# A change to a kernel

A Trainium2 kernel in raw Bass for eight cores. Each change is traced through the code before it is run; then its result is given, and at the end why.

## The inputs

From the reference program:

~~~python
kernel_name = 'mk_prb_d1_jaxref_2048_abe282'
def setup_inputs(seed: int = 0):
    np.random.seed(seed)
    _w = jnp.asarray
    def _L0_attn_setup():
        import jax, jax.numpy as jnp
        import numpy as np
        E, H, KVH, D = (2048, 16, 4, 128)
        HG, R, SYM, VAN = (12, 32, 4, 4)
        BASE = 10000
        EPS = 1e-06
        def _rms_norm(x, w):
            return x * jax.lax.rsqrt(jnp.mean(x * x, axis=-1, keepdims=True) + EPS) * w
        def _rotate_half(x):
            x1, x2 = jnp.split(x, 2, axis=-1)
            return jnp.concatenate([-x2, x1], axis=-1)
        def _rope(q, k):
            S = q.shape[2]
            inv_freq = 1.0 / BASE ** (jnp.arange(0, D, 2, dtype=jnp.float32) / D)
            t = jnp.arange(S, dtype=jnp.float32)
            freqs = jnp.outer(t, inv_freq)
            emb = jnp.concatenate([freqs, freqs], axis=-1)
            cos = jnp.cos(emb)[None, None].astype(q.dtype)
            sin = jnp.sin(emb)[None, None].astype(q.dtype)
            return (q * cos + _rotate_half(q) * sin, k * cos + _rotate_half(k) * sin)
        key = jax.random.key(seed)
        ks = jax.random.split(key, 9)
        B, S = (1, 2048)
        std = 0.02
        return {'x': jax.random.normal(ks[0], (B, S, E), jnp.float32), 'Wq': jax.random.normal(ks[1], (E, E), jnp.float32) * std, 'Wk': jax.random.normal(ks[2], (KVH * D, E), jnp.float32) * std, 'Wv': jax.random.normal(ks[3], (KVH * D, E), jnp.float32) * std, 'Wo': jax.random.normal(ks[4], (E, E), jnp.float32) * std, 'q_norm_w': jnp.ones((D,), jnp.float32), 'k_norm_w': jnp.ones((D,), jnp.float32), 'Wrq': jax.random.normal(ks[5], (HG * R, E), jnp.float32) * 0.01, 'Wrk': jax.random.normal(ks[6], (HG * R, E), jnp.float32) * 0.01, 'graph_scale': jax.random.normal(ks[7], (HG,), jnp.float32) * 0.1}
    _L0_attn_in = _L0_attn_setup()
    def _L0_ffn_setup():
        import jax, jax.numpy as jnp
        import numpy as np
        key = jax.random.key(seed)
        k1, k2, k3, k4, k5 = jax.random.split(key, 5)
        B, L, H, N = (2, 2048, 2048, 8192)
        x = jax.random.normal(k1, (B, L, H), dtype=jnp.float32)
        W0 = jax.random.normal(k2, (N, H), dtype=jnp.float32) * (1.0 / np.sqrt(H))
        bias0 = jax.random.normal(k3, (N,), dtype=jnp.float32) * 0.02
        W1 = jax.random.normal(k4, (H, N), dtype=jnp.float32) * (1.0 / np.sqrt(N))
        bias1 = jax.random.normal(k5, (H,), dtype=jnp.float32) * 0.02
        return {'x': x, 'W0': W0, 'bias0': bias0, 'W1': W1, 'bias1': bias1}
    _L0_ffn_in = _L0_ffn_setup()
    _d = {
        "L0_attn_x": _L0_attn_in["x"],
        "L0_attn_Wq": _L0_attn_in["Wq"],
        "L0_attn_Wk": _L0_attn_in["Wk"],
        "L0_attn_Wv": _L0_attn_in["Wv"],
        "L0_attn_Wo": _L0_attn_in["Wo"],
        "L0_attn_q_norm_w": _L0_attn_in["q_norm_w"],
        "L0_attn_k_norm_w": _L0_attn_in["k_norm_w"],
        "L0_attn_Wrq": _L0_attn_in["Wrq"],
        "L0_attn_Wrk": _L0_attn_in["Wrk"],
        "L0_attn_graph_scale": _L0_attn_in["graph_scale"],
        "L0_ffn_W0": _L0_ffn_in["W0"],
        "L0_ffn_bias0": _L0_ffn_in["bias0"],
        "L0_ffn_W1": _L0_ffn_in["W1"],
        "L0_ffn_bias1": _L0_ffn_in["bias1"],
    }
    _x0 = _d["L0_attn_x"]
    _d["L0_attn_x"] = jax.random.normal(jax.random.fold_in(jax.random.key(seed), 1), (8, 2048, 2048), dtype=_x0.dtype)
    del _x0
    return _d
~~~

## The kernel

This version passes the check below. Parts that the changes do not touch are left out, as marked.

~~~python
import contextlib
import numpy as np
import ml_dtypes
import concourse.bass as bass
import concourse.mybir as mybir
from concourse.bass_utils import run_bass_kernel_spmd
F32 = mybir.dt.float32
BF16 = mybir.dt.bfloat16
AF = mybir.ActivationFunctionType
ALU = mybir.AluOpType
AX = mybir.AxisListType
BFD = ml_dtypes.bfloat16
E = 2048
H = 16
KVH = 4
D = 128
HG = 12
SYM = 4
NEC = 16
WBS = 4
CBS = 8
LAG = 3
O_LAG = 17
INV_SQRT_D = float(1.0 / np.sqrt(np.float32(128.0)))
C_NEGC, C_EPSLN, C_EPSRMS, C_INV_E, C_INV_D, C_HALF, C_ZERO, C_ONE, C_NEGH, C_NEG1 = range(10)
class Use:
    def __init__(self, slot, load, released_by):
        self.slot = slot
        self.load = load
        self.released_by = released_by
def weight_plan(NN):
    load, held, done = [0] * (WBS + 3), [None] * (WBS + 3), {}
    plan = {}
    def use(key, slot):
        load[slot] += 1
        before = held[slot]
        done[key[0]] = done.get(key[0], 0) + 1
        held[slot] = (key[0], done[key[0]])
        plan[key] = Use(slot, 16 * load[slot], before)
# ... lines 40 to 55 left out
def build(S):
    NT = S // 128
    NSC = S // 512
    nc = bass.Bass("TRN2", target_bir_lowering=False)
    d_x = nc.dram_tensor("x", [S, E], F32, kind="ExternalInput").ap()
    d_xT = nc.dram_tensor("xT", [E, S], F32, kind="ExternalInput").ap()
    d_wq = nc.dram_tensor("wq", [H, 128, NEC, 128], F32, kind="ExternalInput").ap()
    d_wk = nc.dram_tensor("wk", [KVH, 128, NEC, 128], F32, kind="ExternalInput").ap()
    d_wv = nc.dram_tensor("wv", [128, 4, 4, 512], F32, kind="ExternalInput").ap()
    d_wrq = nc.dram_tensor("wrq", [3, 128, NEC, 128], F32, kind="ExternalInput").ap()
    d_wrk = nc.dram_tensor("wrk", [3, 128, NEC, 128], F32, kind="ExternalInput").ap()
    d_wo = nc.dram_tensor("wo", [16, 128, NEC, 128], F32, kind="ExternalInput").ap()
    d_w0 = nc.dram_tensor("w0", [64, 128, NEC, 128], F32, kind="ExternalInput").ap()
    d_w1 = nc.dram_tensor("w1", [16, 128, 64, 128], F32, kind="ExternalInput").ap()
    d_qnw = nc.dram_tensor("qnw", [128, 1], F32, kind="ExternalInput").ap()
    d_knw = nc.dram_tensor("knw", [128, 1], F32, kind="ExternalInput").ap()
    d_cos = nc.dram_tensor("costab", [128, S], F32, kind="ExternalInput").ap()
    d_sin = nc.dram_tensor("sintab", [128, S], F32, kind="ExternalInput").ap()
    d_rotm = nc.dram_tensor("rotm", [128, 128], BF16, kind="ExternalInput").ap()
    d_ident = nc.dram_tensor("ident", [128, 128], BF16, kind="ExternalInput").ap()
    d_mask = nc.dram_tensor("maskbuf", [128, 128], BF16, kind="ExternalInput").ap()
    d_gs = nc.dram_tensor("gs2", [128, 3], F32, kind="ExternalInput").ap()
    d_hm = nc.dram_tensor("headmask", [128, 4], F32, kind="ExternalInput").ap()
    d_b0 = nc.dram_tensor("b0r", [128, 64], F32, kind="ExternalInput").ap()
    d_b1 = nc.dram_tensor("b1r", [128, 16], F32, kind="ExternalInput").ap()
    d_cst = nc.dram_tensor("cst", [128, 10], F32, kind="ExternalInput").ap()
    d_onesm = nc.dram_tensor("onesm", [128, 128], BF16, kind="ExternalInput").ap()
    d_y1sp = nc.dram_tensor("y1sp", [E, S], BF16, kind="Internal").ap()
    d_xsp = nc.dram_tensor("xsp", [2, 128, NEC * 512], BF16, kind="Internal").ap()
    d_out = nc.dram_tensor("outT", [E, S], F32, kind="ExternalOutput").ap()
    NN = NSC * H
    KT_O = 0
    V_O = KT_O + 4 * S
    RSQ_O = V_O + NT * 512
    RSK_O = RSQ_O + 3 * S
    QT_O = RSK_O + 3 * S
    AT_O = QT_O + 4 * 512
    P_O = AT_O + 2 * 16 * 512
    WB_O = P_O + 4 * 2048
    TK_O = WB_O + WBS * 2048
    ARENA = 64 * 1024
    XS_O = V_O
    KQSQ_O = P_O
    KRAW_O = P_O + 3 * 512
    KT1_O = P_O + 6 * 512
    KT2_O = P_O + 9 * 512
    KLN_O = P_O + 10 * 512
    KRS_O = P_O + 12 * 512
    plan = weight_plan(NN)
    cx = contextlib.ExitStack()
    EC = cx.enter_context
    xnT = EC(nc.sbuf_tensor("xnT", [128, NEC * S], BF16))
    ar = EC(nc.sbuf_tensor("ar", [128, ARENA], BF16))
    xst = ar[:, XS_O:XS_O + 2 * 4096].bitcast(F32)
    tmp = EC(nc.sbuf_tensor("tmp", [128, 6 * 1024], BF16))
# ... lines 111 to 119 left out
    qln = tmp[:, 2048:3072].bitcast(F32)
    qrs = tmp[:, 3072:4096].bitcast(F32)
    y1s = [tmp[:, 4096 + i * 512:4096 + (i + 1) * 512] for i in range(4)]
    krs = ar[:, KRS_O:KRS_O + 2048].bitcast(F32)
    klnb = ar[:, KLN_O:KLN_O + 1024].bitcast(F32)
    cstS = EC(nc.sbuf_tensor("cstS", [128, 10], F32))
    qnwS = EC(nc.sbuf_tensor("qnwS", [128, 2], F32))
    knwS = EC(nc.sbuf_tensor("knwS", [128, 1], F32))
    hmS = EC(nc.sbuf_tensor("hmS", [128, 4], F32))
    gsS = EC(nc.sbuf_tensor("gsS", [128, 4], F32))
    b0S = EC(nc.sbuf_tensor("b0S", [128, 64], F32))
    b1S = EC(nc.sbuf_tensor("b1S", [128, 16], F32))
    lnS = EC(nc.sbuf_tensor("lnS", [128, 16], F32))
    rotmS = EC(nc.sbuf_tensor("rotmS", [128, 128], BF16))
    identS = EC(nc.sbuf_tensor("identS", [128, 128], BF16))
    onesmS = EC(nc.sbuf_tensor("onesmS", [128, 128], BF16))
    maskS = EC(nc.sbuf_tensor("maskS", [128, 128], BF16))
    statS = EC(nc.sbuf_tensor("statS", [128, 128], F32))
    scb = [EC(nc.psum_tensor("sc%d" % i, [128, 1024], F32)) for i in range(2)]
    ps = [scb[i // 2][:, i % 2 * 512:(i % 2 + 1) * 512] for i in range(4)]
    ps += [EC(nc.psum_tensor("ps%d" % i, [128, 512], F32))[:, :] for i in range(4, 8)]
    trb = [ps[i].bitcast(BF16) for i in (6, 7)]
    def sem(name):
        return EC(nc.semaphore(name))
# ... lines 144 to 161 left out
    s_xev = [sem("xn_first_half_evicted"), sem("xn_second_half_evicted")]
    s_gs = sem("gshalf_done")
    s_qw = sem("q_weight_scaled")
    s_kr = sem("kr_group_matmuls_done")
# ... lines 166 to 172 left out
    s_kt2 = sem("k_sin_product_done")
    s_rev = sem("r_evicted")
    s_vmm = sem("v_matmuls_done")
    s_vev = sem("v_evicted")
    s_qmm = sem("q_matmuls_done")
    s_qsq = sem("q_squares_done")
    s_dmm = sem("q_sumsq_matmul_done")
    s_qln = sem("q_log_done")
    s_qrs = sem("q_rms_factor_done")
    s_qraw = sem("q_scaled")
    s_qt1 = sem("q_cos_product_done")
    s_rot = sem("q_rot_matmul_done")
    s_qt2 = sem("q_sin_product_done")
    s_qT = sem("q_rope_done")
    s_kT = sem("k_rope_done")
    s_z = sem("head_rows_ready")
    s_sc = sem("score_piece_done")
    s_mall = sem("row_max_ready")
    s_max = sem("negated_max_ready")
    s_d = sem("max_step_ready")
    s_exp = sem("exp_done")
    s_w = sem("piece_weights_done")
    s_scl = sem("row_scaled")
    s_ptr = sem("p_batches_transposed")
    s_pev = sem("p_batches_evicted")
    s_av = sem("av_matmuls_done")
# ... lines 199 to 211 left out
    LN_SLOT = {0: 0, 2: 1, 4: 2, 6: 3}
    def xn(ec, t):
        return (t // 512) * NEC * 512 + ec * 512 + t % 512
    def slot_at(slot):
        return WB_O + slot * 2048 if slot < WBS else AT_O + (12288, 8192, 10240)[slot - WBS]
    def tab_at(i):
        return TK_O + i % 2 * 1024
    def pieces(u):
        out = []
        for r in range(2):
            L = 128 * (u // 32 * 4 + u % 2 * 2 + r + 1)
            if L <= 1024:
                out.append((r, 0, L))
            else:
                m = 512 if L <= 1280 else 1024
                out += [(r, 0, m), (r, m, L)]
        return out
    first_piece = [0]
    for u in range(2 * NN):
        first_piece.append(first_piece[-1] + len(pieces(u)))
    def row_len(u, r):
        return 128 * (u // 32 * 4 + u % 2 * 2 + r + 1)
    def p_at(u, r):
        if u < 32:
            return P_O + u % 4 * 1024 + r * 512
        if u < 64:
            return P_O + u % 4 * 2048 + r * 1024
        return u % 4 // 2 * 4096 + r * 2048 + (8192 if u % 2 else P_O)
    def p_in(u):
        return xnT if u >= 64 and u % 2 else ar
    def p_freed(u):
        if u >= 68 or 4 <= u < 32 or 36 <= u < 64:
            return u - 4
        return {32: 29, 33: 31, 64: 61, 66: 63}.get(u)
    def pt_of(v):
        w = row_len(v, 1) * 2 - 128
        if v < 32:
            o = P_O + 4096 + v % 4 * 1024
            return ar[:, o:o + w]
        o = v % 4 * 2048 if v < 64 else v % 2 * 4096
        return xnT[:, o:o + w]
    def pt_freed(v):
        if v >= 64:
            return {64: 62, 65: 64}.get(v, v - 1)
        return v - 3 if v % 32 >= 4 else 0
    def batches(v):
        return (row_len(v, 1) // 128 + 3) // 4
# ... lines 259 to 261 left out
    def by_vector(v, b):
        return v >= 64 and b == 1
    def batch_out(v, b):
        pt = pt_of(v)
        x, y = b * 1024, min(b * 1024 + 1024, row_len(v, 1) * 2 - 128)
        return pt[:, x:y], trb[1][:, 0:y - x]
    def stat(u, i, n=1, step=1):
        o = u % 4 * 32 + i
        return statS[:, o:o + n * step:step]
    def v_bank(tt):
        return ps[tt % 4] if tt < 4 else ps[6]
    def z_at(i):
        return (AT_O + 14336 if i < 16 else WB_O + 6144) + i % 4 * 512
    def z_head(i):
        return i // 16 * H + (i % 16 // 2 if i % 16 < 2 * SYM else i % 16 - SYM)
    def z_first(n):
        return n // H * 16 + (n % H * 2 if n % H < SYM else n % H + SYM)
    def o_bank(o):
        return ps[6] if o < 48 else ps[5 + o % 2]
    def wb(u, i):
        return ar[:, slot_at(u.slot) + i * 128:slot_at(u.slot) + (i + 1) * 128]
    def cring(n):
        return xnT[:, (n + 4) % CBS * 2048:((n + 4) % CBS + 1) * 2048]
    def released(u):
        stage, n = u.released_by
        if stage == "k":
            return s_kr, 30 + n
        if stage == "r":
            return s_kr, 35 + n
        if stage == "v":
            return s_vmm, 16
        return {"q": s_qmm, "o": s_omm}[stage], n
    def xn_half(t, half):
        o = t // 4 * NEC * 512 + half * 8 * 512
        return xnT[:, o:o + 8 * 512].rearrange("p (e t) -> p e t", t=512)[:, :, t % 4 * 128:t % 4 * 128 + 128]
    def ln_at(t):
        return t % 2 * 8
    def ffn_done(n):
        p, r = n // 128, n % 128
        if r < 64:
            return s_w0mm, 2 * (64 * p + r + 1)
        return s_w1blk, 64 * p + r - 63
    def sync_program(e):
        for t in range(NT):
            if t >= 2:
                e.wait_ge(s_norm, t - 1)
            e.dma_start(xst[:, t % 2 * 2048:(t % 2 + 1) * 2048],
                        d_x[t * 128:(t + 1) * 128, :]).then_inc(s_feed[t % 2], 16)
        for half in range(2):
            e.wait_ge(s_xev[half], NT)
        for c in range(2):
            e.dma_start(d_xsp[c, :, :], xnT[:, c * NEC * 512:(c + 1) * NEC * 512]).then_inc(s_xsp, 16)
        def out_tile(n):
            p, eoc, c = n // 32, n % 32 // 2, n % 2
            c += 2 * (1 - p)
            return slice(eoc * 128, (eoc + 1) * 128), slice(c * 512, (c + 1) * 512)
        def store(n):
            r, k = out_tile(n)
            e.wait_ge(s_f2, n + 1)
            e.dma_start(d_out[r, k], fst[:, 512 + n % 2 * 512:1024 + n % 2 * 512]).then_inc(s_out[n % 2], 16)
        e.wait_ge(s_y1ev, 64)
        for i in range(4):
# ... lines 324 to 340 left out
    def vector_program(e):
        step = 0
        def normalise(t):
# ... lines 344 to 346 left out
            if t >= 2:
                e.wait_ge(s_norm, t - 1)
            e.reduce_sum(lnS[:, a:a + 1], xs, axis=AX.X).then_inc(s_sum, 1)
            e.wait_ge(s_sum, t + 1)
            e.wait_ge(s_sq, t + 1)
            e.tensor_scalar(lnS[:, a + 2:a + 4], lnS[:, a:a + 2], 1.0 / 2048.0, None,
                            ALU.mult).then_inc(s_mom, 1)
            e.wait_ge(s_mom, t + 1)
            e.scalar_tensor_tensor(lnS[:, a + 4:a + 5], lnS[:, a + 2:a + 3], lnS[:, a + 2:a + 3],
                                   lnS[:, a + 3:a + 4], ALU.mult, ALU.subtract).then_inc(s_var, 1)
            e.wait_ge(s_rs, t + 1)
            if t >= 2:
                e.wait_ge(s_xtr, 2 * t - 2)
            e.tensor_scalar(xnr[t % 2], xs, lnS[:, a + 2:a + 3], lnS[:, a + 6:a + 7],
                            ALU.subtract, ALU.mult).then_inc(s_norm, 1)
        def evict_xn(t):
            e.wait_ge(s_xtr, 2 * t + 2)
            e.tensor_copy(xn_half(t, 1), trb[1].rearrange("p (e t) -> p e t", t=128)).then_inc(s_xev[1], 1)
        for t in range(4):
            normalise(t)
            if t:
                evict_xn(t - 1)
        evict_xn(3)
        e.wait_ge(s_const, 160)
        e.tensor_scalar(gsS[:, 3:4], gsS[:, 0:1], 0.5, None, ALU.mult).then_inc(s_gs, 1)
        e.tensor_scalar(qnwS[:, 1:2], qnwS[:, 0:1], INV_SQRT_D, None, ALU.mult).then_inc(s_qw, 1)
        for c in range(NSC):
            for s in range(10):
                if c < NSC - 1 and s in LN_SLOT:
                    normalise(4 * (c + 1) + LN_SLOT[s])
                if c < NSC - 1 and s - 3 in LN_SLOT:
                    evict_xn(4 * (c + 1) + LN_SLOT[s - 3])
                if 2 <= s <= 5:
                    k = s - 2
# ... lines 381 to 384 left out
                    if n >= 3:
                        e.wait_ge(s_krot, n - 2)
                        e.wait_ge(s_kt1, n - 2)
                    e.scalar_tensor_tensor(ar[:, raw:raw + 512], ps[(10 * c + k) % 4][:, :], knwS[:, 0:1],
                                           krs[:, n % 2 * 512:(n % 2 + 1) * 512],
                                           ALU.mult, ALU.mult).then_inc(s_kraw, 1)
                    e.wait_ge(s_kraw, n + 1)
                    if k == 0:
# ... lines 393 to 395 left out
                    e.tensor_tensor(ar[:, t1:t1 + 512], ar[:, raw:raw + 512],
                                    ar[:, tab_at(c):tab_at(c) + 512], ALU.mult).then_inc(s_kt1, 1)
                if 4 <= s <= 7:
                    k = s - 4
# ... lines 400 to 404 left out
                    e.tensor_tensor(ar[:, KT2_O:KT2_O + 512], ps[5],
                                    ar[:, tab_at(c) + 512:tab_at(c) + 1024],
                                    ALU.mult).then_inc(s_kt2, 1)
                    e.wait_ge(s_kt2, n + 1)
                    e.wait_ge(s_kt1, n + 1)
# ... lines 410 to 412 left out
        def scale_q(n):
            i = 4 + n // 16
            e.wait_ge(s_qrs, n + 1)
            if n:
                e.wait_ge(s_rot, n)
                e.wait_ge(s_qt1, n)
            e.scalar_tensor_tensor(qraw, ps[6], qnwS[:, 1:2], qrs, ALU.mult, ALU.mult).then_inc(s_qraw, 1)
            e.wait_ge(s_qraw, n + 1)
            if n % 16 == 0:
                e.wait_ge(s_tab[i % 2], 32 * (i // 2 + 1))
            if n:
                e.wait_ge(s_qT, n)
            e.tensor_tensor(qt1, qraw, ar[:, tab_at(i):tab_at(i) + 512], ALU.mult).then_inc(s_qt1, 1)
        def rotate_q(n):
            i = 4 + n // 16
            qo = QT_O + n % 4 * 512
            e.wait_ge(s_rot, n + 1)
            if n:
                e.wait_ge(s_qT, n)
            e.tensor_tensor(qt2, ps[5], ar[:, tab_at(i) + 512:tab_at(i) + 1024], ALU.mult).then_inc(s_qt2, 1)
            e.wait_ge(s_qt2, n + 1)
            e.wait_ge(s_qt1, n + 1)
            e.tensor_tensor(ar[:, qo:qo + 512], qt1, qt2, ALU.add).then_inc(s_qT, 1)
        def tiny(ins):
            nonlocal step
            ins.then_inc(s_dve, 1)
            step += 1
            e.wait_ge(s_dve, step)
# ... lines 441 to 453 left out
        def scale_row(u, r):
            L, p, t = row_len(u, r), p_at(u, r), p_in(u)
            m = pieces(u)[2 * r][2] if u >= 64 else L
            if m < L:
                e.tensor_scalar(t[:, p + m:p + L], t[:, p + m:p + L], stat(u, 27 + 2 * r), None, ALU.mult)
            e.tensor_scalar(t[:, p:p + m], t[:, p:p + m], stat(u, 26 + 2 * r), None, ALU.mult).then_inc(s_scl, 1)
        def evict_p(v, b):
            e.wait_ge(s_ptr, first_batch[v] + b + 1)
            if b == 1 and pt_freed(v):
                e.wait_ge(s_av, pt_freed(v))
            to, bank = batch_out(v, b)
            e.tensor_copy(to, bank).then_inc(s_pev, 1)
        e.wait_ge(s_qw, 1)
        scale_q(0)
# ... lines 468 to 470 left out
        for u in range(2 * NN):
# ... lines 472 to 475 left out
            for k, (r, a, b) in enumerate(cut):
                e.wait_ge(s_sc, pc + 1)
                e.tensor_reduce(stat(u, 2 * r + (a > 0)), scb[pc % 2][:, 0:b - a], axis=AX.X, op=ALU.max,
                                negate=True).then_inc(s_max, 1)
# ... lines 480 to 510 left out
        for n in range(64):
# ... lines 512 to 518 left out
            e.wait_ge(s_y1l[par], 16 * (n // 2 + 1))
            e.scalar_tensor_tensor(fst[:, 0:512], ps[4 + n % 4][:, :], b1S[:, eoc:eoc + 1],
                                   y1l[:, par * 512:(par + 1) * 512], ALU.add, ALU.add).then_inc(s_f1, 1)
            e.wait_ge(s_f1, n + 1)
# ... lines 523 to 528 left out
    def scalar_program(e):
# ... lines 530 to 536 left out
            e.activation(sqd, xst[:, f % 2 * 2048:(f % 2 + 1) * 2048], AF.Square,
                         accum_out=lnS[:, a + 1:a + 2]).then_inc(s_sq, 1)
            e.wait_ge(s_var, t + 1)
            e.activation(lnS[:, a + 5:a + 6], lnS[:, a + 4:a + 5], AF.Ln, bias=cstS[:, C_EPSLN:C_EPSLN + 1],
                         scale=cstS[:, C_NEG1:C_NEG1 + 1]).then_inc(s_lnl, 1)
            e.wait_ge(s_lnl, t + 1)
            e.activation(lnS[:, a + 6:a + 7], lnS[:, a + 5:a + 6], AF.Exp,
                         scale=cstS[:, C_NEGH:C_NEGH + 1]).then_inc(s_rs, 1)
        e.dma_start(cstS[:, :], d_cst[:, :]).then_inc(s_cst, 16)
        for dst, csrc in ((qnwS[:, 0:1], d_qnw), (knwS, d_knw), (gsS[:, 0:3], d_gs), (hmS, d_hm), (b0S, d_b0), (b1S, d_b1),
                          (rotmS, d_rotm), (identS, d_ident), (onesmS, d_onesm), (maskS, d_mask)):
            e.dma_start(dst[:, :], csrc[:, :]).then_inc(s_const, 16)
        e.wait_ge(s_cst, 16)
        def evict_xn(t):
            e.wait_ge(s_xtr, 2 * t + 1)
            e.activation(xn_half(t, 0), trb[0].rearrange("p (e t) -> p e t", t=128), AF.Copy).then_inc(s_xev[0], 1)
        for t in range(4):
            normalise(t)
            if t:
                evict_xn(t - 1)
        evict_xn(3)
        e.wait_ge(s_gs, 1)
        for c in range(NSC):
            for s in range(10):
# ... lines 561 to 577 left out
                                 scale=cstS[:, C_INV_D:C_INV_D + 1]).then_inc(s_kln, 1)
                    e.wait_ge(s_kln, n + 1)
                    if n >= 2:
                        e.wait_ge(s_kraw, n - 1)
                    e.activation(krs[:, n % 2 * 512:(n % 2 + 1) * 512], klnb, AF.Exp,
                                 scale=cstS[:, C_NEGH:C_NEGH + 1]).then_inc(s_krs, 1)
                if s >= 4:
                    i = s - 4
                    e.wait_ge(s_kr, 10 * c + s + 1)
                    if i < 3:
                        ro = RSQ_O + i * S + c * 512
                        e.activation(ar[:, ro:ro + 512], ps[(10 * c + s) % 4][:, :], AF.Copy).then_inc(s_rev, 1)
                    else:
                        ro = RSK_O + (i - 3) * S + c * 512
                        gcol = 3 if i == 3 else i - 3
                        e.activation(ar[:, ro:ro + 512], ps[(10 * c + s) % 4][:, :], AF.Identity,
                                     scale=gsS[:, gcol:gcol + 1]).then_inc(s_rev, 1)
        def evict_v(tt):
            e.wait_ge(s_vmm, tt + 1)
            if tt == 0:
                e.wait_ge(s_norm, NT)
            e.activation(ar[:, V_O + tt * 512:V_O + (tt + 1) * 512], v_bank(tt),
                         AF.Copy).then_inc(s_vev, 1)
        def square_q(n):
            e.wait_ge(s_qmm, n + 1)
            if n:
                e.wait_ge(s_dmm, n)
            else:
                e.wait_ge(s_xtr, 2 * NT)
            e.activation(qsq, ps[6], AF.Square).then_inc(s_qsq, 1)
        def rms_q(n):
            e.wait_ge(s_dmm, n + 1)
            if n:
                e.wait_ge(s_qrs, n)
            e.activation(qln, ps[5], AF.Ln, bias=cstS[:, C_EPSRMS:C_EPSRMS + 1],
                         scale=cstS[:, C_INV_D:C_INV_D + 1]).then_inc(s_qln, 1)
            e.wait_ge(s_qln, n + 1)
            if n:
                e.wait_ge(s_qraw, n)
            e.activation(qrs, qln, AF.Exp, scale=cstS[:, C_NEGH:C_NEGH + 1]).then_inc(s_qrs, 1)
        def evict_av(v):
            sc, h, pr = v // 32, v // 2 % 16, v % 2
            e.wait_ge(s_av, v + 1)
            if sc >= 2 and v % 32 == 0:
                e.wait_ge(s_omm, 16 * (sc - 1))
            ao = AT_O + sc % 2 * 8192 + h * 512 + pr * 256
            e.activation(ar[:, ao:ao + 256], ps[4][:, 0:256], AF.Copy).then_inc(s_aT, 1)
        def evict_y1(o):
            e.wait_ge(s_omm, o + 1)
            if o >= 4:
                e.wait_ge(s_y1st[o % 4], 16 * (o // 4))
            e.activation(y1s[o % 4], o_bank(o), AF.Copy).then_inc(s_y1ev, 1)
        def wait_for_p(u):
            if p_freed(u) is not None:
                e.wait_ge(s_ptr, first_batch[p_freed(u) + 1])
            elif u in (34, 35):
                e.wait_ge(s_av, 30 + 2 * (u - 34))
            elif u == 65:
                e.wait_ge(s_xsp, 32)
                e.wait_ge(s_qmm, 32)
        def evict_p(v, b):
            e.wait_ge(s_ptr, first_batch[v] + b + 1)
            if b == 0 and pt_freed(v):
                e.wait_ge(s_av, pt_freed(v))
            if v == 32 and b == 0:
                e.wait_ge(s_xsp, 32)
                e.wait_ge(s_qmm, 16)
            to, bank = batch_out(v, b)
            e.activation(to, bank, AF.Copy).then_inc(s_pev, 1)
        def gelu(p, j, half):
            if p and j % 16 == 0 and half == 0:
                e.wait_ge(s_w1blk, 64 - 3 + j // 16)
            g = (64 * p + j) * 2 + half
            e.wait_ge(s_w0mm, g + 1)
            e.activation(ar[:, j * 1024 + half * 512:j * 1024 + (half + 1) * 512], ps[g % 4],
                         AF.Gelu, bias=b0S[:, j:j + 1]).then_inc(s_gelu, 1)
        square_q(0)
        evict_v(0)
# ... lines 656 to 706 left out
    def tensor_program(e):
        e.wait_ge(s_const, 160)
        def bank_free(G):
            if G < 4:
                return
            c, s = (G - 4) // 10, (G - 4) % 10
            if G - 4 >= 40:
                e.wait_ge(s_vev, G - 43)
            elif s < 4:
                e.wait_ge(s_kraw, 4 * c + s + 1)
            else:
                e.wait_ge(s_rev, 6 * c + s - 3)
        def transpose_xn(t):
            e.wait_ge(s_norm, t + 1)
            for half in range(2):
                if t:
                    e.wait_ge(s_xev[half], t)
                for i in range(8):
                    ec = half * 8 + i
                    mm = e.transpose(trb[half][:, i * 128:(i + 1) * 128], xnr[t % 2][:, ec * 128:(ec + 1) * 128],
                                     identS[:, :])
                mm.then_inc(s_xtr, 1)
        for t in range(4):
            transpose_xn(t)
        for c in range(NSC):
            for half in range(2):
                e.wait_ge(s_xev[half], 4 * (c + 1))
            for s in range(10):
                G = 10 * c + s
# ... lines 736 to 741 left out
                for ec in range(NEC):
                    mm = e.matmul(ps[G % 4][:, :], ar[:, wo + ec * 128:wo + (ec + 1) * 128],
                                  xnT[:, xn(ec, c * 512):xn(ec, c * 512) + 512],
                                  start=(ec == 0), stop=(ec == NEC - 1))
                mm.then_inc(s_kr, 1)
                if 2 <= s <= 5:
                    n = 4 * c + s - 2
# ... lines 749 to 764 left out
        def value(tt):
# ... lines 766 to 769 left out
            if tt == 0:
                for i in range(4):
                    e.wait_ge(s_wload[i], plan[("v", i)].load)
            for ec in range(NEC):
                vo = WB_O + ec // 4 * 2048 + ec % 4 * 512
                mm = e.matmul(v_bank(tt), xnT[:, xn(ec, tt * 128):xn(ec, tt * 128) + 128],
                              ar[:, vo:vo + 512], start=(ec == 0), stop=(ec == NEC - 1))
            mm.then_inc(s_vmm, 1)
        def query(n, lo=0, hi=NEC):
            u, sc = plan[("q", n)], n // 16
            if lo == 0:
                e.wait_ge(s_wload[u.slot], u.load)
                if n:
                    e.wait_ge(s_qraw, n)
# ... lines 784 to 790 left out
            if hi == NEC:
                mm.then_inc(s_qmm, 1)
        def sum_q(n):
            e.wait_ge(s_qsq, n + 1)
            if n:
                e.wait_ge(s_qt2, n)
            else:
                e.wait_ge(s_kt2, 16)
            e.matmul(ps[5], onesmS[:, :], qsq, start=True, stop=True).then_inc(s_dmm, 1)
        def rot_q(n):
            e.wait_ge(s_qraw, n + 1)
            e.wait_ge(s_qln, n + 1)
            e.matmul(ps[5], rotmS[:, :], qraw, start=True, stop=True).then_inc(s_rot, 1)
        def output(o, lo=0, hi=NEC):
            u, sc = plan[("o", o)], o // 16
            if lo == 0:
                e.wait_ge(s_wload[u.slot], u.load)
                if o >= 48:
                    e.wait_ge(s_y1ev, o - 1)
                elif o:
                    e.wait_ge(s_y1ev, o)
                e.wait_ge(s_qraw, min(o + O_LAG + 3, NN))
                e.wait_ge(s_aT, 32 * (sc + 1))
            for ec in range(lo, hi):
                ao = AT_O + sc % 2 * 8192 + ec * 512
                mm = e.matmul(o_bank(o), wb(u, ec), ar[:, ao:ao + 512], start=(ec == 0), stop=(ec == NEC - 1))
            if hi == NEC:
                mm.then_inc(s_omm, 1)
        def scores(u, r, a, b, pc):
            n, sc, h = u // 2, u // 32, u // 2 % 16
            g, c = h // 4, h // 4
            last = b == row_len(u, r)
            so = (u % 2 * 2 + r) * 128
            qo = QT_O + n % 4 * 512 + so
            if pc >= 2:
                e.wait_ge(s_exp, pc - 1)
            if h < HG and a == 0 and r == 0 and u % 2 == 0:
                e.wait_ge(s_z, z_first(n + 1))
            for x in range(a, b, 512):
                y = min(x + 512, b)
                bank = scb[pc % 2][:, x - a:y - a]
                diag = last and y == b
                mm = e.matmul(bank, ar[:, qo:qo + 128], ar[:, KT_O + g * S + x:KT_O + g * S + y],
                              start=True, stop=(h >= HG and not diag))
                if diag:
                    mm = e.matmul(scb[pc % 2][:, y - a - 128:y - a], identS[:, :], maskS[:, :],
                                  start=False, stop=(h >= HG))
                if h < HG:
                    z = z_at(z_first(n)) + so
                    mm = e.matmul(bank, ar[:, z:z + 128], ar[:, RSK_O + c * S + x:RSK_O + c * S + y],
                                  start=False, stop=(h >= SYM))
                if h < SYM:
                    z = z_at(z_first(n) + 1) + so
                    mm = e.matmul(bank, ar[:, z:z + 128], ar[:, RSQ_O + c * S + x:RSQ_O + c * S + y],
                                  start=False, stop=True)
            mm.then_inc(s_sc, 1)
        def attend(v, part, parts):
            g, nt = v // 2 % 16 // 4, row_len(v, 1) // 128
            lo, hi = nt * part // parts, nt * (part + 1) // parts
            if part == 0:
                e.wait_ge(s_pev, first_batch[v + 1])
                if v:
                    e.wait_ge(s_aT, v)
            for tt in range(lo, hi):
                x = 0 if tt < nt - 1 else 128
                mm = e.matmul(ps[4][:, x:256], ar[:, V_O + tt * 512 + g * 128:V_O + tt * 512 + (g + 1) * 128],
                              pt_of(v)[:, tt * 256:(tt + 1) * 256 - x], start=(tt == 0), stop=(tt == nt - 1))
            if part == parts - 1:
                mm.then_inc(s_av, 1)
        def transpose_p(v, b):
            nt, B = row_len(v, 1) // 128, first_batch[v] + b
# ... lines 862 to 866 left out
            for tt in range(4 * b, min(4 * b + 4, nt)):
                for r in range(2):
                    if r == 1 or tt < nt - 1:
                        p = p_at(v, r) + tt * 128
                        mm = e.transpose(trb[1][:, o:o + 128], p_in(v)[:, p:p + 128], identS[:, :])
                        o += 128
            mm.then_inc(s_ptr, 1)
        def expand(p, j, halves=(0, 1)):
            w = 128 * p + j
            e.wait_ge(s_cload[w % CBS], 16 * (w // CBS + 1))
            for half in halves:
                g = (64 * p + j) * 2 + half
                if g >= 4:
                    e.wait_ge(s_gelu, g - 3)
                for ec in range(NEC):
                    mm = e.matmul(ps[g % 4], cring(w)[:, ec * 128:(ec + 1) * 128],
                                  xnT[:, xn(ec, (2 + half) * 512):xn(ec, (2 + half) * 512) + 512],
                                  start=(ec == 0), stop=(ec == NEC - 1))
                mm.then_inc(s_w0mm, 1)
        query(0)
        value(0)
# ... lines 888 to 895 left out
        e.wait_ge(s_kT, 16)
        e.wait_ge(s_rev, 24)
        pc = 0
        for u in range(2 * NN):
# ... lines 900 to 936 left out
        for p in range(2):
# ... lines 938 to 943 left out
            for eoc in range(16):
                n = 32 * p + 2 * eoc
                for q in range(4):
# ... lines 947 to 952 left out
                    for half in range(2):
# ... lines 954 to 958 left out
                        if q == 3 and half == 0:
                            mm.then_inc(s_w1mm, 1)
                    mm.then_inc(s_w1blk, 1)
    def gpsimd_program(e):
        uses = list(plan)
        def load(k):
            if k >= len(uses):
                return
            key = uses[k]
            u = plan[key]
            if key[0] == "v":
                src = d_wv[:, key[1], :, :]
            elif key[0] == "k":
                src = d_wk[key[1], :, :, :]
            else:
                src = {"q": d_wq, "o": d_wo}[key[0]][key[1] % 16, :, :, :]
            if u.released_by:
                free, value = released(u)
                e.wait_ge(free, value)
            e.dma_start(ar[:, slot_at(u.slot):slot_at(u.slot) + 2048], src).then_inc(s_wload[u.slot], 16)
        def ffn_load(n):
            r = n % 128
            src = d_w0[r, :, :, :] if r < 64 else d_w1[(r - 64) // 4, :, r % 4 * 16:(r % 4 + 1) * 16, :]
            if n >= CBS:
                free, value = ffn_done(n - CBS)
                e.wait_ge(free, value)
            e.dma_start(cring(n), src).then_inc(s_cload[n % CBS], 16)
        def tables(i):
            c, to = i % 4, tab_at(i)
            for src in (d_cos, d_sin):
                e.dma_start(ar[:, to:to + 512], src[:, c * 512:(c + 1) * 512]).then_inc(s_tab[i % 2], 16)
                to += 512
        def store_y1(o):
            e.wait_ge(s_y1ev, o + 1)
            e.dma_start(d_y1sp[o % 16 * 128:(o % 16 + 1) * 128, o // 16 * 512:(o // 16 + 1) * 512],
                        y1s[o % 4]).then_inc(s_y1st[o % 4], 16)
        def x_here(t):
            e.wait_ge(s_feed[t % 2], 16 * (t // 2 + 1))
        for k in range(4):
            x_here(k)
            load(k)
            if k == 1:
                tables(0)
        for i in range(6):
            x_here((3, 4, 4, 5, 5, 6)[i])
            src = d_wrq[i, :, :, :] if i < 3 else d_wrk[i - 3, :, :, :]
            e.dma_start(ar[:, AT_O + i * 2048:AT_O + (i + 1) * 2048], src).then_inc(s_rload[i], 16)
        tables(1)
        load(8)
        for i in range(2, 5):
            e.wait_ge(s_kT, 4 * (i - 1))
            tables(i)
        for k in range(4, 8):
            load(k)
        load(9)
        load(10)
        e.wait_ge(s_kT, 16)
        tables(5)
        def head_rows(n):
            c, j, i = n % H // 4, n % H % 4, z_first(n)
            for x, ro in enumerate((RSQ_O, RSK_O) if n % H < SYM else (RSQ_O,)):
                if i + x >= 4:
                    e.wait_ge(s_sc, first_piece[2 * z_head(i + x - 4) + 2])
                if i + x == 16:
                    e.wait_ge(s_vmm, NT)
                o = ro + c * S + n // H * 512
                z = z_at(i + x)
                e.tensor_scalar(ar[:, z:z + 512], ar[:, o:o + 512], hmS[:, j:j + 1], None,
                                ALU.mult).then_inc(s_z, 1)
        e.wait_ge(s_rev, 24)
        head_rows(0)
        load(11)
        k = 12
        for n in range(NN):
            if n + 1 < NN and (n + 1) % H < HG:
                head_rows(n + 1)
            if n in (18, 34):
                e.wait_ge(s_qT, n - 2)
                tables(6 + n // 34)
            if n < 12:
                load(k)
                k += 1
            if n == 12:
                for i in range(3):
                    load(k)
                    k += 1
            if H <= n + 2 < NN:
                load(k)
                k += 1
            if n >= O_LAG:
                load(k)
                k += 1
            if n > O_LAG:
# ... lines 1052 to 1069 left out
    with cx:
        block = EC(nc.Block())
        block.sync(sync_program)
        block.vector(vector_program)
# ... lines 1074 to 1077 left out
def _colblocks(WT, nb):
    K, N = WT.shape
    assert N == nb * 128
    return np.ascontiguousarray(WT.reshape(K // 128, 128, nb, 128).transpose(2, 1, 0, 3))
def _host_inputs(S, L0_attn_Wq, L0_attn_Wk, L0_attn_Wv, L0_attn_Wo,
                 L0_attn_q_norm_w, L0_attn_k_norm_w, L0_attn_Wrq, L0_attn_Wrk,
                 L0_attn_graph_scale, L0_ffn_W0, L0_ffn_bias0, L0_ffn_W1,
                 L0_ffn_bias1):
    f32 = np.float32
    base = {}
    base["wq"] = _colblocks(np.ascontiguousarray(L0_attn_Wq.T), 16)
    base["wk"] = _colblocks(np.ascontiguousarray(L0_attn_Wk.T), 4)
    base["wv"] = np.ascontiguousarray(
        np.ascontiguousarray(L0_attn_Wv.T).reshape(4, 4, 128, 512).transpose(2, 0, 1, 3))
    base["wrq"] = _colblocks(np.ascontiguousarray(L0_attn_Wrq.T), 3)
    base["wrk"] = _colblocks(np.ascontiguousarray(L0_attn_Wrk.T), 3)
    base["wo"] = _colblocks(np.ascontiguousarray(L0_attn_Wo.T), 16)
    base["w0"] = _colblocks(np.ascontiguousarray(L0_ffn_W0.T), 64)
    base["w1"] = _colblocks(np.ascontiguousarray(L0_ffn_W1.T), 16)
    qw = np.asarray(L0_attn_q_norm_w, f32)
    kw = np.asarray(L0_attn_k_norm_w, f32)
    base["qnw"] = np.ascontiguousarray(qw.reshape(128, 1))
    base["knw"] = np.ascontiguousarray(kw.reshape(128, 1))
    expnt = np.arange(0, 128, 2, dtype=f32) / f32(128.0)
    invf = (f32(1.0) / np.power(f32(10000.0), expnt)).astype(f32)
    t = np.arange(S, dtype=f32)
    freqs = np.outer(t, invf).astype(f32)
    emb = np.concatenate([freqs, freqs], axis=1)
    base["costab"] = np.ascontiguousarray(np.cos(emb).T.astype(f32))
    base["sintab"] = np.ascontiguousarray(np.sin(emb).T.astype(f32))
    rotm = np.zeros((128, 128), np.float32)
    for d in range(64):
        rotm[d + 64, d] = -1.0
        rotm[d, d + 64] = 1.0
    base["rotm"] = rotm.astype(BFD)
    base["ident"] = np.eye(128, dtype=BFD)
    mp = np.arange(128)[:, None]
    mm_ = np.arange(128)[None, :]
    base["maskbuf"] = np.where(mm_ <= mp, 0.0, -1e30).astype(BFD)
    gs = np.asarray(L0_attn_graph_scale, f32)
    gs2 = np.zeros((128, 3), f32)
    for c in range(3):
        gs2[:, c] = gs[4 * c + np.arange(128) // 32]
    base["gs2"] = gs2
    base["headmask"] = (np.arange(128)[:, None] // 32 == np.arange(4)[None, :]).astype(f32)
    base["b0r"] = np.ascontiguousarray(np.asarray(L0_ffn_bias0, f32).reshape(64, 128).T)
    base["b1r"] = np.ascontiguousarray(np.asarray(L0_ffn_bias1, f32).reshape(16, 128).T)
    cst = np.zeros((128, 10), f32)
    cst[:, 1] = 1e-5
    cst[:, 2] = 1e-6
    cst[:, 3] = 1.0 / 2048.0
    cst[:, 4] = 1.0 / 128.0
    cst[:, 5] = 0.5
# ... lines 1131 to 1133 left out
    cst[:, 9] = -1.0
    base["cst"] = cst
    base["onesm"] = np.ones((128, 128), BFD)
    return base
def kernel(L0_attn_x, L0_attn_Wq, L0_attn_Wk, L0_attn_Wv, L0_attn_Wo,
           L0_attn_q_norm_w, L0_attn_k_norm_w, L0_attn_Wrq, L0_attn_Wrk,
           L0_attn_graph_scale, L0_ffn_W0, L0_ffn_bias0, L0_ffn_W1, L0_ffn_bias1):
    S = L0_attn_x.shape[1]
    base = _host_inputs(S, L0_attn_Wq, L0_attn_Wk, L0_attn_Wv, L0_attn_Wo,
                        L0_attn_q_norm_w, L0_attn_k_norm_w, L0_attn_Wrq,
                        L0_attn_Wrk, L0_attn_graph_scale, L0_ffn_W0,
                        L0_ffn_bias0, L0_ffn_W1, L0_ffn_bias1)
    nc = build(S)
    B = L0_attn_x.shape[0]
# ... lines 1148 to 1158 left out
~~~

## The check

Each version is built for the chip and then run in the instruction-level simulator with its race detector on. The run must end, and the outputs must be finite and agree with the reference within bounds. A version can fail by a data race, a semaphore race, a deadlock, NaN or inf, wrong values, a read of memory that it has not written, or a refusal by the build. The simulator fills memory that was never written with NaN and refuses most reads of bytes that still belong to an earlier tile. The race detector takes semaphore waits and drains, with what follows from them, as order. Queue order serves between TensorE's matmuls and transposes, except in the row-tile case below; on another engine it does not order a compute instruction's write after an earlier compute instruction's read, whatever the distance. It also counts as data races, when nothing orders them, two engines on one PSUM bank and 32-partition quadrant, reads included; two matmuls from different row tiles of one tiling mode into one bank and quadrant; and two Pool instructions in which different Q7 cores both read or both write the same 16 partitions, the cores being counted from each operand's start partition. A wait on an engine's compute instruction covers its earlier compute instructions. Most reads of SBUF or PSUM bytes last written under another tensor's name are refused, padding included.

## Change 1, to the kernel above

~~~diff
--- before.py
+++ after.py
@@ -74,7 +74,7 @@
     d_rotm = nc.dram_tensor("rotm", [128, 128], BF16, kind="ExternalInput").ap()
     d_ident = nc.dram_tensor("ident", [128, 128], BF16, kind="ExternalInput").ap()
     d_mask = nc.dram_tensor("maskbuf", [128, 128], BF16, kind="ExternalInput").ap()
-    d_gs = nc.dram_tensor("gs2", [128, 3], F32, kind="ExternalInput").ap()
+    d_gs = nc.dram_tensor("gs2", [128, 4], F32, kind="ExternalInput").ap()
     d_hm = nc.dram_tensor("headmask", [128, 4], F32, kind="ExternalInput").ap()
     d_b0 = nc.dram_tensor("b0r", [128, 64], F32, kind="ExternalInput").ap()
     d_b1 = nc.dram_tensor("b1r", [128, 16], F32, kind="ExternalInput").ap()
@@ -126,7 +126,7 @@
     qnwS = EC(nc.sbuf_tensor("qnwS", [128, 2], F32))
     knwS = EC(nc.sbuf_tensor("knwS", [128, 1], F32))
     hmS = EC(nc.sbuf_tensor("hmS", [128, 4], F32))
-    gsS = EC(nc.sbuf_tensor("gsS", [128, 4], F32))
+    gsS = EC(nc.sbuf_tensor("gsS", [128, 6], F32))
     b0S = EC(nc.sbuf_tensor("b0S", [128, 64], F32))
     b1S = EC(nc.sbuf_tensor("b1S", [128, 16], F32))
     lnS = EC(nc.sbuf_tensor("lnS", [128, 16], F32))
@@ -186,6 +186,8 @@
     s_qT = sem("q_rope_done")
     s_kT = sem("k_rope_done")
     s_z = sem("head_rows_ready")
+    s_zm = sem("pair_rows_cleared")
+    s_zd = sem("pair_rows_copied")
     s_sc = sem("score_piece_done")
     s_mall = sem("row_max_ready")
     s_max = sem("negated_max_ready")
@@ -270,12 +272,18 @@
         return statS[:, o:o + n * step:step]
     def v_bank(tt):
         return ps[tt % 4] if tt < 4 else ps[6]
-    def z_at(i):
-        return (AT_O + 14336 if i < 16 else WB_O + 6144) + i % 4 * 512
-    def z_head(i):
-        return i // 16 * H + (i % 16 // 2 if i % 16 < 2 * SYM else i % 16 - SYM)
-    def z_first(n):
-        return n // H * 16 + (n % H * 2 if n % H < SYM else n % H + SYM)
+    def z_at(n):
+        h = n % H
+        return (AT_O + 14336 if n < H else WB_O + 6144) + (h % 2 + (0 if h < SYM else 2)) * 512
+    def z_before(n):
+        h = n % H
+        if h % HG >= 2 and h not in (4, 5):
+            return n - 2
+        return n - H + (2 if h < SYM else 6) if n >= 2 * H else None
+    def rk_at(h):
+        if h < SYM:
+            return RSQ_O if h < 2 else RSK_O
+        return RSK_O + h // 4 * S
     def o_bank(o):
         return ps[6] if o < 48 else ps[5 + o % 2]
     def wb(u, i):
@@ -311,6 +319,17 @@
             e.wait_ge(s_xev[half], NT)
         for c in range(2):
             e.dma_start(d_xsp[c, :, :], xnT[:, c * NEC * 512:(c + 1) * NEC * 512]).then_inc(s_xsp, 16)
+        e.wait_ge(s_rev, 24)
+        for n in range(NN):
+            h = n % H
+            if h < SYM:
+                e.wait_ge(s_zm, 2 if n < H else 4)
+                if z_before(n) is not None:
+                    e.wait_ge(s_sc, first_piece[2 * z_before(n) + 2])
+                a, o = h % 2 * 64, rk_at(h) + n // H * 512
+                for to, at in ((a, a + 32), (a + 32, a)):
+                    e.dma_start(ar[to:to + 32, z_at(n):z_at(n) + 512],
+                                ar[at:at + 32, o:o + 512]).then_inc(s_zd, 16)
         def out_tile(n):
             p, eoc, c = n // 32, n % 32 // 2, n % 2
             c += 2 * (1 - p)
@@ -368,7 +387,7 @@
                 evict_xn(t - 1)
         evict_xn(3)
         e.wait_ge(s_const, 160)
-        e.tensor_scalar(gsS[:, 3:4], gsS[:, 0:1], 0.5, None, ALU.mult).then_inc(s_gs, 1)
+        e.tensor_scalar(gsS[:, 4:6], gsS[:, 0:4:3], 0.5, None, ALU.mult).then_inc(s_gs, 1)
         e.tensor_scalar(qnwS[:, 1:2], qnwS[:, 0:1], INV_SQRT_D, None, ALU.mult).then_inc(s_qw, 1)
         for c in range(NSC):
             for s in range(10):
@@ -543,7 +562,7 @@
             e.activation(lnS[:, a + 6:a + 7], lnS[:, a + 5:a + 6], AF.Exp,
                          scale=cstS[:, C_NEGH:C_NEGH + 1]).then_inc(s_rs, 1)
         e.dma_start(cstS[:, :], d_cst[:, :]).then_inc(s_cst, 16)
-        for dst, csrc in ((qnwS[:, 0:1], d_qnw), (knwS, d_knw), (gsS[:, 0:3], d_gs), (hmS, d_hm), (b0S, d_b0), (b1S, d_b1),
+        for dst, csrc in ((qnwS[:, 0:1], d_qnw), (knwS, d_knw), (gsS[:, 0:4], d_gs), (hmS, d_hm), (b0S, d_b0), (b1S, d_b1),
                           (rotmS, d_rotm), (identS, d_ident), (onesmS, d_onesm), (maskS, d_mask)):
             e.dma_start(dst[:, :], csrc[:, :]).then_inc(s_const, 16)
         e.wait_ge(s_cst, 16)
@@ -584,12 +603,11 @@
                 if s >= 4:
                     i = s - 4
                     e.wait_ge(s_kr, 10 * c + s + 1)
-                    if i < 3:
-                        ro = RSQ_O + i * S + c * 512
+                    ro = (RSQ_O if i < 3 else RSK_O) + i % 3 * S + c * 512
+                    if i in (1, 2):
                         e.activation(ar[:, ro:ro + 512], ps[(10 * c + s) % 4][:, :], AF.Copy).then_inc(s_rev, 1)
                     else:
-                        ro = RSK_O + (i - 3) * S + c * 512
-                        gcol = 3 if i == 3 else i - 3
+                        gcol = {0: 4, 3: 5}.get(i, i - 3)
                         e.activation(ar[:, ro:ro + 512], ps[(10 * c + s) % 4][:, :], AF.Identity,
                                      scale=gsS[:, gcol:gcol + 1]).then_inc(s_rev, 1)
         def evict_v(tt):
@@ -818,14 +836,17 @@
                 mm.then_inc(s_omm, 1)
         def scores(u, r, a, b, pc):
             n, sc, h = u // 2, u // 32, u // 2 % 16
-            g, c = h // 4, h // 4
+            g = h // 4
             last = b == row_len(u, r)
             so = (u % 2 * 2 + r) * 128
             qo = QT_O + n % 4 * 512 + so
             if pc >= 2:
                 e.wait_ge(s_exp, pc - 1)
             if h < HG and a == 0 and r == 0 and u % 2 == 0:
-                e.wait_ge(s_z, z_first(n + 1))
+                if h < SYM:
+                    e.wait_ge(s_zd, 32 * (sc * SYM + h + 1))
+                else:
+                    e.wait_ge(s_z, sc * (HG - SYM) + h - SYM + 1)
             for x in range(a, b, 512):
                 y = min(x + 512, b)
                 bank = scb[pc % 2][:, x - a:y - a]
@@ -836,12 +857,8 @@
                     mm = e.matmul(scb[pc % 2][:, y - a - 128:y - a], identS[:, :], maskS[:, :],
                                   start=False, stop=(h >= HG))
                 if h < HG:
-                    z = z_at(z_first(n)) + so
-                    mm = e.matmul(bank, ar[:, z:z + 128], ar[:, RSK_O + c * S + x:RSK_O + c * S + y],
-                                  start=False, stop=(h >= SYM))
-                if h < SYM:
-                    z = z_at(z_first(n) + 1) + so
-                    mm = e.matmul(bank, ar[:, z:z + 128], ar[:, RSQ_O + c * S + x:RSQ_O + c * S + y],
+                    z = z_at(n) + so
+                    mm = e.matmul(bank, ar[:, z:z + 128], ar[:, rk_at(h) + x:rk_at(h) + y],
                                   start=False, stop=True)
             mm.then_inc(s_sc, 1)
         def attend(v, part, parts):
@@ -1014,23 +1031,26 @@
         load(10)
         e.wait_ge(s_kT, 16)
         tables(5)
+        def clear_pairs(n):
+            for j in range(2):
+                rows = slice(64 * (1 - j), 64 * (1 - j) + 64)
+                e.memset(ar[rows, z_at(n + j):z_at(n + j) + 512], 0.0).then_inc(s_zm, 1)
         def head_rows(n):
-            c, j, i = n % H // 4, n % H % 4, z_first(n)
-            for x, ro in enumerate((RSQ_O, RSK_O) if n % H < SYM else (RSQ_O,)):
-                if i + x >= 4:
-                    e.wait_ge(s_sc, first_piece[2 * z_head(i + x - 4) + 2])
-                if i + x == 16:
-                    e.wait_ge(s_vmm, NT)
-                o = ro + c * S + n // H * 512
-                z = z_at(i + x)
-                e.tensor_scalar(ar[:, z:z + 512], ar[:, o:o + 512], hmS[:, j:j + 1], None,
-                                ALU.mult).then_inc(s_z, 1)
+            h = n % H
+            if z_before(n) is not None:
+                e.wait_ge(s_sc, first_piece[2 * z_before(n) + 2])
+            o = RSQ_O + h // 4 * S + n // H * 512
+            e.tensor_scalar(ar[:, z_at(n):z_at(n) + 512], ar[:, o:o + 512], hmS[:, h % 4:h % 4 + 1], None,
+                            ALU.mult).then_inc(s_z, 1)
+        clear_pairs(0)
+        load(11)
         e.wait_ge(s_rev, 24)
-        head_rows(0)
-        load(11)
         k = 12
         for n in range(NN):
-            if n + 1 < NN and (n + 1) % H < HG:
+            if n == 13:
+                e.wait_ge(s_vmm, NT)
+                clear_pairs(H)
+            if SYM <= (n + 1) % H < HG:
                 head_rows(n + 1)
             if n in (18, 34):
                 e.wait_ge(s_qT, n - 2)
@@ -1089,8 +1109,12 @@
     base["wk"] = _colblocks(np.ascontiguousarray(L0_attn_Wk.T), 4)
     base["wv"] = np.ascontiguousarray(
         np.ascontiguousarray(L0_attn_Wv.T).reshape(4, 4, 128, 512).transpose(2, 0, 1, 3))
-    base["wrq"] = _colblocks(np.ascontiguousarray(L0_attn_Wrq.T), 3)
-    base["wrk"] = _colblocks(np.ascontiguousarray(L0_attn_Wrk.T), 3)
+    wrq, wrk = np.array(L0_attn_Wrq.T), np.array(L0_attn_Wrk.T)
+    pairs = np.stack([wrk[:, :128].reshape(E, SYM, 32), wrq[:, :128].reshape(E, SYM, 32)], axis=2)
+    wrq[:, :128] = pairs[:, :2].reshape(E, 128)
+    wrk[:, :128] = pairs[:, 2:].reshape(E, 128)
+    base["wrq"] = _colblocks(wrq, 3)
+    base["wrk"] = _colblocks(wrk, 3)
     base["wo"] = _colblocks(np.ascontiguousarray(L0_attn_Wo.T), 16)
     base["w0"] = _colblocks(np.ascontiguousarray(L0_ffn_W0.T), 64)
     base["w1"] = _colblocks(np.ascontiguousarray(L0_ffn_W1.T), 16)
@@ -1115,9 +1139,13 @@
     mm_ = np.arange(128)[None, :]
     base["maskbuf"] = np.where(mm_ <= mp, 0.0, -1e30).astype(BFD)
     gs = np.asarray(L0_attn_graph_scale, f32)
-    gs2 = np.zeros((128, 3), f32)
-    for c in range(3):
+    gs2 = np.zeros((128, 4), f32)
+    for c in (1, 2):
         gs2[:, c] = gs[4 * c + np.arange(128) // 32]
+    pair = np.arange(128) // 64
+    rk = np.arange(128) // 32 % 2 == 0
+    gs2[:, 0] = np.where(rk, gs[pair], 2.0)
+    gs2[:, 3] = np.where(rk, gs[2 + pair], 2.0)
     base["gs2"] = gs2
     base["headmask"] = (np.arange(128)[:, None] // 32 == np.arange(4)[None, :]).astype(f32)
     base["b0r"] = np.ascontiguousarray(np.asarray(L0_ffn_bias0, f32).reshape(64, 128).T)
~~~

### Trace

1. The diff, in order.
   - `d_gs` becomes [128, 4], `gsS` becomes [128, 6], and the constant load covers `gsS[:, 0:4]`.
   - New semaphores are `s_zm` (memsets) and `s_zd` (DMA copies).
   - `z_at`, `z_before` and `rk_at` replace the i-indexed slots; four slots of 512 remain.
   - The sync queue gains a loop over n with two 32-partition DMAs per symmetric head.
   - The vector engine writes `gsS[:, 4:6]` from columns 0 and 3.
   - The scalar r eviction scales i = 0 and i = 3 by columns 4 and 5.
   - `scores` waits on `s_zd` or `s_z` and issues one matmul where symmetric heads had two.
   - Pool gains `clear_pairs` and a shorter `head_rows`.
   - The host interleaves rk and rq columns and builds four `gs2` columns.

2. Host layout: is the mathematics kept? `pairs` stacks (rk, rq) per head, so `pairs[:, :2]` gives block 0 of wrq the rows rk0, rq0, rk1, rq1. Block 0 of wrk gets heads 2 and 3. `gs2[:, 0]` is gs[pair] on rk rows and 2.0 on rq rows; the multiply by 0.5 gives 0.5·gs and 1. `gs2[:, 3]` does the same for heads 2 and 3. With `gcol = {0: 4, 3: 5}.get(i, i - 3)`, i = 4 and 5 use columns 1 and 2, which the host fills. For head 0, z rows 0-31 receive source rows 32-63 (rq) and z rows 32-63 receive rk. The product with `rk_at(0)` is rq·rk' + rk'·rq, the sum of the two old matmuls. The values agree.

3. The scale operands: who writes columns 4 and 5? `e.tensor_scalar(gsS[:, 4:6], gsS[:, 0:4:3], ...).then_inc(s_gs, 1)` follows `e.wait_ge(s_const, 160)`. There are still ten constant DMAs, and the scalar engine waits `s_gs` before the evictions. Step 3 of the slice gives columns 0 and 3, two elements on each side. Column 3 is now loaded from DRAM and no longer written by the vector engine. Closed.

4. Slots. For n < 16, symmetric heads use AT_O+14336 and +14848, and heads 4 to 11 use +15360 and +15872. For n ≥ 16 the base is WB_O+6144. `clear_pairs(0)` clears rows 64-127 of slot 0 and rows 0-63 of slot 1. The copies for h even land on rows 0-63 and for h odd on rows 64-127, so each slot is fully written before use. Slots 0 and 1 belong only to symmetric heads, so the zeros survive. The r weights end at AT_O+12288 and the extra slots end at AT_O+14336, so the early memset meets none of them. The arena sums to 65536 elements, equal to `ARENA`.

5. The second clear sits at n = 13, after `e.wait_ge(s_vmm, NT)`. The old code wrote the same slot from n = 15 with the same wait. Whether a query load uses slot 3 in between depends on `weight_plan`, which is partly left out, so this is not decided here.

6. Pool cores: do the memsets at start partition 64 meet another Pool write by a different core on the same bytes? Slots 0 and 1 are written by Pool only in `clear_pairs`, and the two memsets of a pair touch different slots. `head_rows` writes slots 2 and 3 at partition 0 with all cores aligned. The bytes are disjoint.

7. Reuse: `z_before(2)` = 0, `z_before(3)` = 1, `z_before(6)` = 4, `z_before(32)` = 18 and `z_before(36)` = 26. Each names the last user of the same slot, and `s_sc >= first_piece[2*m + 2]` covers both of its u. For n = 16, 17, 20 and 21 the function gives None: the area is new, and Pool's `s_vmm` wait covers it, directly for `head_rows` and through `s_zm >= 4` for the sync DMAs. Closed.

8. Deadlock? The sync loop stands before `e.wait_ge(s_y1ev, 64)`, and n = 51 needs only head 49's scores. `s_zm` reaches 2 before Pool waits on `s_rev`, and reaches 4 at n = 13, before head 16 is needed. Pool at n = 13 has waited on scores up to head 9 at most, from `head_rows(11)`. PE's wait for head 16 comes after these. No cycle shows in the printed lines.

9. `s_zd`: one semaphore counts all the copies, two per head, 16 each. PE waits `e.wait_ge(s_zd, 32 * (sc * SYM + h + 1))`. Is each value reachable only by the copies it is meant to cover?
   - n = 0: sync waits `s_rev` 24 and `s_zm` 2, has no `z_before`, and issues DMAs A0 and A1 (+16 each).
   - n = 1: `z_before(1)` is None, the `s_zm` wait is already satisfied, so B0 and B1 are issued at once. No wait separates them from A0 and A1.
   - PE for head 0 waits for 32. Four DMAs, worth 64, are in flight.

   The Trainium skill's DMA page states that completion is not FIFO per issuing engine, and that with two DMAs in flight on one semaphore a wait can pass before the earlier one has landed, because the later one's engine completions fill the count. Thus 32 can be met by B0 and B1, or by a mixture, with A0 or A1 still writing. Same queue order does not close the question.

10. Does some other wait order A before B or before the matmul? PE's neighbouring waits in `scores` are `s_exp` and, for h ≥ SYM, `s_z`; neither covers the copies. Sync itself never waits on `s_zd`. The fault recurs: n = 2 is issued once head 0's scores are done, possibly while B is in flight and PE waits for 64. At n = 16 and 17 there is again no wait between the four copies, with PE waiting for 160. At n = 32 and 33 the waits are on scores of heads 18 and 19, both long done by then. Elsewhere the printed semaphores avoid this: `s_feed[t % 2]`, `s_wload[u.slot]`, `s_rload[i]`, and `s_const` waited only at its total.

11. Consequence: the wait for 32 can be met by different increments, which is a semaphore race. The same gap also leaves PE's read of z unordered with the copy's write, a data race that follows from it. Within a single head the pair of copies would be sound, since 32 would be the total outstanding; the second head in flight breaks it.

12. Weighing: layout, scales, zero padding, slot reuse and progress close. The `s_zd` sharing does not, and it is present from the first symmetric head on every schedule, since nothing orders the copies of n = 0 and n = 1. It is met at PE's first `s_zd` wait, before any wrong value could reach an output. The forecast is a semaphore race, with a data race on the z slot as the nearest alternative report.

Verdict before the run: it fails with a semaphore race (chance of passing: 7 in 100).

### Result

The version failed with a semaphore race.

~~~text
SemaphoreRace: PE (I-9639) waits for semaphore $167 pair_rows_copied >= 32, which can be met by SP (I-82) (incremented it to 16), SP (I-83) (incremented it to 32) and also by SP (I-85) (incremented it to 48), SP (I-86) (incremented it to 64): on hardware the wait may pass after either.
~~~

## Trying a fix

Step 9 found this: PE's wait for 32 counts head 0's I-82 and I-83, while head 1's I-85 and I-86 also raise $167. Each head parity needs its own semaphore; reuse then follows earlier scores. Separately, half-height memsets assign partitions 64-127 to other Q7 cores than `head_rows`; full-height ones align.

~~~diff
--- before.py
+++ after.py
@@ -188,5 +188,5 @@
     s_z = sem("head_rows_ready")
     s_zm = sem("pair_rows_cleared")
-    s_zd = sem("pair_rows_copied")
+    s_zd = [sem("even_pair_rows_copied"), sem("odd_pair_rows_copied")]
     s_sc = sem("score_piece_done")
     s_mall = sem("row_max_ready")
@@ -330,5 +330,5 @@
                 for to, at in ((a, a + 32), (a + 32, a)):
                     e.dma_start(ar[to:to + 32, z_at(n):z_at(n) + 512],
-                                ar[at:at + 32, o:o + 512]).then_inc(s_zd, 16)
+                                ar[at:at + 32, o:o + 512]).then_inc(s_zd[h % 2], 16)
         def out_tile(n):
             p, eoc, c = n // 32, n % 32 // 2, n % 2
@@ -845,5 +845,5 @@
             if h < HG and a == 0 and r == 0 and u % 2 == 0:
                 if h < SYM:
-                    e.wait_ge(s_zd, 32 * (sc * SYM + h + 1))
+                    e.wait_ge(s_zd[h % 2], 32 * ((sc * SYM + h) // 2 + 1))
                 else:
                     e.wait_ge(s_z, sc * (HG - SYM) + h - SYM + 1)
@@ -1034,6 +1034,5 @@
         def clear_pairs(n):
             for j in range(2):
-                rows = slice(64 * (1 - j), 64 * (1 - j) + 64)
-                e.memset(ar[rows, z_at(n + j):z_at(n + j) + 512], 0.0).then_inc(s_zm, 1)
+                e.memset(ar[:, z_at(n + j):z_at(n + j) + 512], 0.0).then_inc(s_zm, 1)
         def head_rows(n):
             h = n % H
~~~

Heads 0, 2, 16 and 18 wait for 32, 64, 96 and 128 on the even semaphore. Copies for 2 and 18 follow scores of 0 and 16; those for 16 follow `s_zm` 4, which Pool reaches after head 9. Odd heads match. The full memsets precede every copy. One extra semaphore should fit. The main risk is the `s_vmm` wait at n = 13, which rests on left-out lines and may hide a deadlock or overlap. Chance of passing: 82 in 100.

The patched version passed the check.

The run confirms the parity split, which cures the race; the patched version was not run on a chip. The memset hunk was not tested alone and is unproven: of the "half-height memsets" only the one starting at partition 64 shifts its cores. "Each head parity needs its own semaphore" is too strong; waits in the sync loop would also do. "The full memsets precede every copy" is false: the second pair follows the copies of heads 0 to 3, though each pair precedes the copies into its own slots.

## Why change 1 failed

The deciding rule is the one step 9 takes from the Trainium skill's DMA page; a chip would be harmed, since PE could read z rows that have not landed (not run on a chip).

Before the change Pool wrote every head row and counted it on `s_z`. A wait on an engine's compute instruction covers its earlier compute instructions, so one shared count was enough there. The increments of DMA copies in flight on one semaphore come in no such order.

The trace in hindsight. Steps 9 to 11 decided it. Step 10 has a false clause: at n = 32 and 33 "the waits are on scores of heads 18 and 19, both long done by then". Sync has last waited for head 17's scores (at n = 19), so it really blocks on head 18 and then issues n = 32's copies at once, where on the single semaphore they can also help meet head 19's wait for 256.

Step 11's second fault is absent from the patched version, whose parity waits cover it. Step 6 compares bytes, while the check counts the 16 partitions that two Q7 cores share: the memset that starts at partition 64 and `head_rows` put different cores on partitions 64 to 127, and whether a wait orders them rests on left-out lines. Step 5 left the `weight_plan` question open; the patched version leaves the plan and the place of the second clear alone and passes, so for the simulator that doubt closes.

To carry over. When a change adds DMA copies counted on one semaphore, list for each wait which later copies can already be issued by then. If their counts can make up the threshold, give each in-flight slot its own semaphore, as the DMA page advises, or let the issuing engine wait for the earlier copies before it issues the later ones.
